# A change to a kernel

A Trainium2 kernel in raw Bass. Each change is traced through the code before it is run; then its result is given, and at the end why.

## The inputs

From the reference program:

~~~python
kernel_name = 'mk_perceiver_d2_seqx_r4_2c8ace'
~~~

The reference program's inputs, by name, type and shape:

~~~text
x: float32 [1, 128, 256]
ctx_768: float32 [1, 12544, 192]
mask_1x1xSxS2_bk0: bool [1, 1, 128, 12544]
L0_xattn_Wq: float32 [256, 256]
L0_xattn_bq: float32 [256]
L0_xattn_Wk: float32 [192, 256]
L0_xattn_bk: float32 [256]
L0_xattn_Wv: float32 [192, 256]
L0_xattn_bv: float32 [256]
L0_xattn_Wo: float32 [256, 256]
L0_xattn_bo: float32 [256]
L0_attn_Wk: float32 [64, 256]
L0_attn_Wv: float32 [64, 256]
L0_attn_Wq: float32 [64, 256]
L0_attn_Wg: float32 [1, 256]
L0_attn_bg: float32 [1]
L0_attn_Wo: float32 [256, 64]
L0_ffn_W1: float32 [1024, 256]
L0_ffn_b1: float32 [1024]
L0_ffn_W2: float32 [256, 1024]
L0_ffn_b2: float32 [256]
L1_xattn_ln_gamma: float32 [256]
L1_xattn_ln_beta: float32 [256]
L1_xattn_Wq: float32 [256, 1024]
L1_xattn_Wkv: float32 [192, 2048]
L1_xattn_Wo: float32 [1024, 256]
L1_xattn_bo: float32 [256]
L1_attn_Wq: float32 [256, 256]
L1_attn_Wk: float32 [256, 256]
L1_attn_Wv: float32 [256, 256]
L1_attn_Wo: float32 [256, 256]
L1_attn_alibi_slopes: float32 [16]
L1_attn_power: float32 [1]
L1_ffn_packed_weight: int32 [16384]
L1_ffn_weight_scale: float32 [1]
L1_ffn_bias: float32 [256]
~~~

## The kernel

This version passes the check below. Parts that the changes do not touch are left out, as marked.

~~~python
from contextlib import ExitStack
import numpy as np
import concourse.bass as bass
from concourse import mybir
F32 = mybir.dt.float32
F32R = mybir.dt.float32r
BF16 = mybir.dt.bfloat16
I32 = mybir.dt.int32
U8 = mybir.dt.uint8
ALU = mybir.AluOpType
ACT = mybir.ActivationFunctionType
AX_X = mybir.AxisListType.X
AX_XY = mybir.AxisListType.XY
P = 128
T = 128
C = 256
CKV = 192
S2 = 12544
H = 16
HQ = H * T
D0 = C // H
D1 = 64
INNER = H * D1
M0 = 64
FF = 4 * C
CH = 896
NCH = S2 // CH
TPC = CH // P
NB = CH // 2
HALVES = 2 * TPC
GROUPS = H // 2
NSUP = NCH // 2
WARM_UP = 14
CLAMP = 10000.0
EPS_LN = 1e-5
BIG = 1.0e30
K_ID, K_TRI, K_ONE, K_DIST, K_SEL, K_HEAD = 0, 128, 256, 384, 512, 640
K_PAR = 648
K_END = 650
R_BV0, R_BO0, R_B2, R_GAM, R_BET, R_BO1, R_FB = range(7)
W_AH, W_AL, W_BH, W_BL = range(4)
X_AH, X_AL, X_B = range(3)
PAIRS = [(W_AH, X_AH), (W_AL, X_AH), (W_AH, X_AL), (W_BH, X_B), (W_BL, X_B)]
KEYS_AT = [0, 1, 2, 3]
VALUES_AT = [4, 5, 6, 7, 8, 9, 10]
K_ORDER = [1 + sorted(KEYS_AT + VALUES_AT).index(u) for u in KEYS_AT]
V_ORDER = [1 + sorted(KEYS_AT + VALUES_AT).index(u) for u in VALUES_AT]
TURNS = ["x0", "o0", "x1", "x2", "x3", "x4", "o4", "x5"]
UNITS = 2 * H
SLOTS = 4
def pair_order(extra):
    order = []
    for h in range(H):
        order += [("above", h), ("base", h)] + extra.get(h, [])
    return order
FULL = pair_order({2: [("keys", 0)], 5: [("keys", 1)], 8: [("diff", 0)], 11: [("diff", 1)]})
LAST = pair_order({1: [("key0", 0)], 4: [("key0", 1)], 7: [("value0", 0)], 9: [("value0", 1)],
                   11: [("value0", 2)], 13: [("value0", 3)]})
def unit_bank(order, kind, i):
    return 2 * (order.index((kind, i)) % 4)
def turn(tag):
    return TURNS.index(tag) + 1
class Signals(dict):
    def __init__(self, nc, ctx):
        super().__init__()
        self.nc, self.ctx = nc, ctx
    def __missing__(self, name):
        self[name] = self.ctx.enter_context(self.nc.semaphore(name))
        return self[name]
def perceiver(nc, a, out):
    with ExitStack() as ctx:
        S = Signals(nc, ctx)
        def sb(name, shape, dt=F32):
            return ctx.enter_context(nc.sbuf_tensor(name, shape, dt))
        ps = ctx.enter_context(nc.psum_tensor("ps", [P, 8, 512], F32))
        raw = sb("raw", [P, 2, CH])
        ct = sb("ct", [P, 2, 3, CH], F32R)
        khl = sb("khl", [P, 2, 2, CH], F32R)
        ks = sb("ks", [P, 2 * GROUPS * CH], F32R)
# ... lines 80 to 87 left out
        oacc_flat = oacc[:, :, :].rearrange("p a q -> p (a q)")
        wk0 = sb("wk0", [P, 4, C], F32R)
        wv0 = sb("wv0", [P, 4, C], F32R)
        ffw = sb("ffw", [P, 4096])
# ... lines 92 to 100 left out
        x5 = khl[:, 0, :, :]
        scrap = v17[:, 0:1024].bitcast(BF16)
        stage = pr_flat[:, 0:SLOTS * CH].rearrange("p (i k n) -> p i k n", i=SLOTS, k=2)
        con = sb("con", [P, K_END])
        rows = sb("rows", [P, 7, C])
        x = sb("x", [P, C])
        xn = sb("xn", [P, C])
        xnT = sb("xnT", [P, 2, T])
        wq0 = sb("wq0", [P, 3, C])
        bk0 = sb("bk0", [P, 2])
        wo0 = sb("wo0", [P, 2, C])
        zero = sb("zero", [P, 512], BF16)
        selr = sb("selr", [P, P], F32R)
        neg = sb("neg", [P, T])
        st6 = sb("st6", [P, 6])
        mv = sb("mv", [P, 2])
        rstd = sb("rstd", [P, 1])
        expo = sb("expo", [P, 3])
        cm = sb("cm", [P, H])
        mx = sb("mx", [P, H])
        mhi = sb("mhi", [P, H], F32R)
        ml = sb("ml", [P, H, 32])
        peak = sb("peak", [P, 1])
        large = sb("large", [P, 1])
        clipf = sb("clipf", [1, 1], I32)
        cnt = sb("cnt", [P, 8])
        cf = sb("cf", [1, 2, 8])
        cq = sb("cq", [1, 8, NSUP])
        sup = sb("sup", [1, 2, 8], I32)
        wsum = sb("wsum", [P, 2])
        thr = sb("thr", [P, 4])
        pause2 = sb("pause2", [P, 2])
        pause = sb("pause", [P, 4])
        rl = sb("rl", [P, H])
        on = sb("on", [P, C])
        onT = sb("onT", [P, 2, T])
        a0w = sb("a0w", [P, 2, 3 * M0 + 1])
# ... lines 138 to 169 left out
        def bank(b, n=1):
            return ps[:, b:b + n, :].rearrange("p b n -> p (b n)")
# ... lines 172 to 174 left out
        def _(sp):
            def load(dst, src, name):
                sp.dma_start(dst, src).then_inc(S[name], 16)
            def carry_wait():
                sp.sem_inc(S["carried"], 1)
# ... lines 180 to 209 left out
            def load_sum0(c):
                sp.wait_ge(S["e0_lo"], c + 1)
                load(raw[:, 0, :], ctx_t[0:P, bass.ds(c * CH, CH)], "e0_raw")
                load(raw[0:64, 1, :], ctx_t[P:CKV, bass.ds(c * CH, CH)], "e0_raw")
                load(raw[64:P, 1, :], ctx_t[P:CKV, bass.ds(c * CH, CH)], "e0_raw")
            def stack_keys(c, b):
                sp.wait_ge(S["e0_klo"], 4 * c + 6)
                carry_wait()
                sp.wait_ge(S["e0_score"], HALVES * (c + 1))
                for slot, part in ((0, 0), (1, 0), (2, 1)):
                    for g in range(4):
                        sp.dma_start(ks_v[32 * slot:32 * slot + 32, b, g::4, :].bitcast(F32),
                                     khl[32 * g:32 * g + 32, part, :, :].bitcast(F32)
                                     ).then_inc(S[f"e0_keys{b}"], 16)
# ... lines 224 to 266 left out
            sp.wait_ge(S["stored"], 16)
        @block.gpsimd
        def _(pool):
            pool.sem_inc(S["e0_lo"], 1)
            pool.sem_inc(S["m1_negm"], 2)
            pool.sem_inc(S["e1_split"], 1)
            def carry_waits(at=2):
                nc.gpsimd.tensor_tensor(pause[:, at:at + 1], pause[:, 1:2], pause[:, 1:2], ALU.add)
            powers = [0]
            def power(x, exponent):
                powers[0] += 1
                pool.wait_ge(S["to_power"], powers[0])
                nc.gpsimd.tensor_tensor(x, x, exponent, ALU.pow).then_inc(S["power"], 1)
            nc.gpsimd.memset(expo[:, 0:1], -0.5).then_inc(S["expo"], 1)
            nc.gpsimd.memset(expo[:, 1:3], 0.5).then_inc(S["expo"], 1)
            nc.gpsimd.memset(pause[:, 1:2], 0.0).then_inc(S["expo"], 1)
            def load_max0(c):
                if c >= 2:
                    pool.wait_ge(S["m0_proj"], 2 * c + 2)
                pool.dma_start(ct[:, c % 2, X_AH, :], ctx_t[0:P, c * CH:(c + 1) * CH]).then_inc(S[f"m0_ct{c % 2}"], 16)
                pool.dma_start(ct[0:64, c % 2, X_B, :], ctx_t[P:CKV, c * CH:(c + 1) * CH]).then_inc(S[f"m0_ct{c % 2}"], 16)
            load_max0(0)
            load_max0(1)
            pool.wait_ge(S["expo"], 3)
            power(rstd[:, :], expo[:, 0:1])
            pool.wait_ge(S["power"], 1)
            nc.gpsimd.memset(ks[96:P, 4 * CH:k0_at - 8 * T].bitcast(F32), 1.0).then_inc(S["ks_ones"], 1)
            pool.wait_ge(S["ks_ones"], 1)
            def split_lo0(c, b):
                pool.wait_ge(S["e0_hi"], c + 1)
                pool.wait_ge(S["e0_lo"], c + 1)
                nc.gpsimd.tensor_tensor(ct[:, b, X_AL, :], raw[:, 0, :], ct[:, b, X_AH, :].bitcast(F32),
                                        ALU.subtract).then_inc(S["e0_alo"], 1)
                pool.wait_ge(S["e0_alo"], c + 1)
                nc.gpsimd.tensor_tensor(ct[64:P, b, X_B, :], raw[64:P, 1, :],
                                        ct[64:P, b, X_B, :].bitcast(F32), ALU.subtract
                                        ).then_inc(S["e0_lo"], 1)
            for c in range(2, NCH):
                load_max0(c)
            split_lo0(0, 0)
            pool.wait_ge(S["e0_lo"], 2)
            pool.wait_ge(S["m0_head"], UNITS * NSUP)
            nc.gpsimd.memset(ks[96:P, 0:4 * CH].bitcast(F32), 1.0).then_inc(S["ks_ones"], 1)
            pool.wait_ge(S["ks_ones"], 2)
            split_lo0(1, 1)
            pool.wait_ge(S["e0_lo"], 3)
            pool.wait_ge(S["m0_ml"], 1)
            nc.gpsimd.memset(ks[96:P, k0_at - 8 * T:].bitcast(F32), 1.0).then_inc(S["ks_ones"], 1)
            pool.wait_ge(S["ks_ones"], 3)
            with pool.Fori(2, NCH, 2) as c:
# ... lines 317 to 321 left out
            for n in range(4):
                w, k = ffw[:, 1024 * n:1024 * n + 1024], n // 2
                nc.gpsimd.tensor_scalar(wraw_flat, w, thr[:, 2 + k:3 + k], None, ALU.is_lt
                                        ).then_inc(S["tern"], 1)
                nc.gpsimd.tensor_scalar(w, w, thr[:, k:k + 1], None, ALU.is_gt).then_inc(S["tern"], 1)
                pool.wait_ge(S["tern"], 3 * n + 2)
                nc.gpsimd.tensor_tensor(w, w, wraw_flat, ALU.subtract).then_inc(S["tern"], 1)
                pool.wait_ge(S["tern"], 3 * n + 3)
            power(rstd[:, :], expo[:, 0:1])
# ... lines 331 to 333 left out
            pool.wait_ge(S["power"], 5)
            nc.gpsimd.memset(x5[64:96, :, :].bitcast(F32), 1.0).then_inc(S["x5_ones"], 1)
            pool.wait_ge(S["x5_ones"], 1)
            nc.gpsimd.memset(nm[:, :], 0.0).then_inc(S["sums_zero"], 1)
            pool.wait_ge(S["sums_zero"], 1)
            pool.wait_ge(S["e0_proj"], 11 * NCH + 22)
            nc.gpsimd.memset(ct[64:P, :, X_B, :].bitcast(F32), 0.0).then_inc(S["xb_zero"], 1)
            pool.wait_ge(S["xb_zero"], 1)
            pool.wait_ge(S["skips"], 1)
            total = pool.value_load(sup[0:1, 1, NSUP:NSUP + 1], min_val=0, max_val=NSUP)
            with pool.Fori(0, NSUP) as n:
                with pool.If(total - n > 0):
                    for b in range(2):
# ... lines 347 to 349 left out
                        carry_waits()
                        nc.gpsimd.tensor_scalar(negm[:, b, :], mq[:, b, :], 1.0, BIG, ALU.subtract,
                                                ALU.mult).then_inc(S["m1_negm"], 1)
            pool.wait_ge(S["m1_negm"], 2 * total + 2)
            carry_waits(3)
            with pool.Fori(0, NSUP) as n:
                with pool.If(total - n > 0):
                    for b in range(2):
# ... lines 358 to 363 left out
                        zeros = lambda rows: pause[0:rows, 1:2].to_broadcast([rows, CH])
                        nc.gpsimd.tensor_tensor(ct[:, b, X_AH, :], raw[:, 0, :], zeros(P), ALU.add
                                                ).then_inc(S["e1_hi"], 1)
                        nc.gpsimd.tensor_tensor(ct[:, b, X_B, :], raw[:, 1, :], zeros(P), ALU.add
                                                ).then_inc(S["e1_hi"], 1)
                        nc.gpsimd.tensor_tensor(x5[0:64, b, :], raw[0:64, 1, :], zeros(64), ALU.add
                                                ).then_inc(S["e1_hi"], 1)
                        pool.wait_ge(S["e1_hi"], 4 * g + 3)
                        nc.gpsimd.tensor_tensor(ct[:, b, X_AL, :], raw[:, 0, :],
                                                ct[:, b, X_AH, :].bitcast(F32), ALU.subtract
                                                ).then_inc(S["e1_hi"], 1)
                        pool.wait_ge(S["e1_hi"], 4 * g + 4)
                        nc.gpsimd.tensor_tensor(ct[64:P, b, X_B, :], raw[64:P, 1, :],
                                                ct[64:P, b, X_B, :].bitcast(F32), ALU.subtract
                                                ).then_inc(S["e1_split"], 1)
            power(rstd[:, :], expo[:, 0:1])
            power(rstd[:, :], expo[:, 0:1])
        @block.scalar
        def _(act):
# ... lines 383 to 386 left out
            act.sem_inc(S["e1_v"], 1)
            def transposed(tag, src, dst):
                act.wait_ge(S["turned"], turn(tag))
                nc.scalar.copy(dst, src).then_inc(S["turned_sb"], 1)
            def xnT_copy(tag):
                transposed(tag, ps[:, 0, 0:2 * T], xnT[:, :, :].rearrange("p k t -> p (k t)"))
            act.wait_ge(S["ld_wkv0"], 48)
            for w, i in ((wk0, 0), (wv0, 1)):
                nc.scalar.copy(w[:, W_AH, :], wraw[:, i, 0, :])
                last = nc.scalar.copy(w[:, W_BH, :], wraw[:, i, 1, :])
            last.then_inc(S["w0_hi"], 1)
            xnT_copy("x0")
            def base_keys(s, t):
                if t == 0:
                    act.wait_ge(S["m0_head"], UNITS * s)
                act.wait_ge(S["m0_proj"], 4 * s + t + 5)
                at = unit_bank(FULL, "keys", t) if s > 0 else 4 + 2 * t
                nc.scalar.activation(kn[s % 2][:, 0, t, :].rearrange("p (k n) -> p k n", k=2), ps[:, at:at + 2, 0:NB],
                                     ACT.Identity, bias=bk0[:, t:t + 1]).then_inc(S["m0_keys"], 1)
            def split_hi0(c, b):
                act.wait_ge(S["e0_raw"], 48 * (c + 1))
                act.wait_ge(S["e0_proj"], 11 * c + 11)
                nc.scalar.copy(ct[:, b, X_AH, :], raw[:, 0, :])
                nc.scalar.copy(ct[:, b, X_B, :], raw[:, 1, :]).then_inc(S["e0_hi"], 1)
            def above_base(s, h):
                at = unit_bank(FULL if s < NSUP - 1 else LAST, "above", h)
                act.wait_ge(S["m0_head"], UNITS * s + 2 * h + 1 + UNITS)
                act.wait_ge(S["m0_red"], H * s + h - SLOTS + 1 + H)
                nc.scalar.activation(stage[:, h % SLOTS], ps[:, at:at + 2, 0:NB], ACT.Relu
                                     ).then_inc(S["m0_staged"], 1)
            for t in range(2):
                base_keys(0, t)
            for s in range(NSUP - 1):
                for h in range(H):
                    above_base(s, h)
                    if h in (3, 6):
                        base_keys(s + 1, (3, 6).index(h))
                    if h == 8 and s == NSUP - 2:
                        act.wait_ge(S["m0_proj"], 4 * (NSUP - 1) + 6)
                        split_hi0(0, 0)
                if s == 4:
                    act.wait_ge(S["ld_ffw"], 32)
                    for k in range(2):
                        nc.scalar.activation(scrap, ffw[:, 2048 * k:2048 * k + 2048], ACT.Abs,
                                             accum_out=wsum[:, k:k + 1]).then_inc(S["wsum"], 1)
                        act.wait_ge(S["wsum"], k + 1)
            def key_block_hi(c, i, proj, stacked):
                t, n = i // 2, i % 2
                act.wait_ge(S["e0_proj"], proj)
                if stacked is not None and i == 0:
                    act.wait_ge(S[stacked[0]], stacked[1])
                nc.scalar.activation(khl[:, 0, t, n * NB:(n + 1) * NB], ps[:, 5 + i % 2, 0:NB], ACT.Identity,
                                     bias=bk0[:, t:t + 1]).then_inc(S["e0_khi"], 1)
            for h in range(H):
                above_base(NSUP - 1, h)
                if h in (2, 5):
                    t = (2, 5).index(h)
                    at = unit_bank(LAST, "key0", t)
                    act.wait_ge(S["e0_proj"], 22 + 2 * t + 2)
                    nc.scalar.activation(khl[:, 0, t, :].rearrange("p (k n) -> p k n", k=2), ps[:, at:at + 2, 0:NB],
                                         ACT.Identity, bias=bk0[:, t:t + 1]).then_inc(S["e0_khi"], 2)
            act.wait_ge(S["m0_proj"], 4 * NSUP + 4)
            split_hi0(1, 1)
            act.wait_ge(S["m0_row"], 1)
            nc.scalar.copy(qs[96:P, :], bank(0, 4)[96:P, :]).then_inc(S["qs_max"], 1)
            for k in range(2):
                act.wait_ge(S["nm_row"], k + 1)
                nc.scalar.copy(nm[:, 1024 * k:1024 * k + 1024], bank(2 * k, 2)).then_inc(S["nm"], 1)
            def chunk0(c, b, i2, keys, split):
                for u in range(HALVES):
                    g = HALVES * c + u
                    act.wait_ge(S["e0_ok"], g + 1)
                    act.wait_ge(S["e0_pv"], g + 11)
                    nc.scalar.activation(pr[:, (HALVES * b + u) % 4, :], bank(2 * (u % 2), 2), ACT.Exp
                                         ).then_inc(S["e0_exp"], 1)
                    if keys and u - 1 in KEYS_AT:
                        i = KEYS_AT.index(u - 1)
                        key_block_hi(c + 1, i, 22 + 11 * (c + 1) + K_ORDER[i], (f"e0_keys{b}", 192 * (i2 + 1)))
                    if split and u == 9:
                        split_hi0(c + 2, b)
            with act.Fori(0, (NCH - 2) // 2) as i2:
                for b in range(2):
                    chunk0(2 * i2 + b, b, i2, True, True)
            chunk0(NCH - 2, 0, NSUP - 1, True, False)
            chunk0(NCH - 1, 1, NSUP - 1, False, False)
            act.wait_ge(S["e0_pv"], HALVES * NCH + 14)
            nc.scalar.copy(oacc[:, :, :].rearrange("p a q -> p (a q)"), ps[:, 4, :]).then_inc(S["o0_read"], 1)
            def onT_copy(tag):
                transposed(tag, ps[:, 0, 0:2 * T], onT[:, :, :].rearrange("p k t -> p (k t)"))
# ... lines 476 to 493 left out
            nc.scalar.copy(wv1[:, W_AH, :], wv1raw[:, 0, :])
            nc.scalar.copy(wv1[:, W_BH, :], wv1raw[:, 1, :]).then_inc(S["wv1_hi"], 1)
            xnT_copy("x3")
            for i in range(2):
# ... lines 498 to 505 left out
            with act.Fori(0, NSUP) as n:
                with act.If(total - n > 0):
                    for b in range(2):
                        g = 2 * n + b
                        act.wait_ge(S["m1_raw"], 32 * (g + 1))
                        act.wait_ge(S["m1_head"], H * g + H)
                        nc.scalar.copy(ct[:, b, X_AH, :], raw[:, 0, :])
                        nc.scalar.copy(ct[0:64, b, X_B, :], raw[0:64, 1, :]).then_inc(S["m1_split"], 1)
            act.wait_ge(S["m1_row"], 1)
            nc.scalar.copy(asp[64:96, 3, :], bank(0, 4)[64:96, :]).then_inc(S["a5_max"], 1)
# ... lines 516 to 542 left out
                nc.scalar.activation(pr[:, k, :], pr[:, k, :], ACT.Exp, scale=slp[:, H:H + 1]
                                     ).then_inc(S["sa_exp"], 1)
            onT_copy("o4")
            xnT_copy("x5")
        @block.vector
        def _(dve):
            V = nc.vector
            steps = [0]
            def link(ins):
                steps[0] += 1
                ins.then_inc(S["dve_step"], 1)
                dve.wait_ge(S["dve_step"], steps[0])
            powers = [0]
            def on_pool(what):
                powers[0] += 1
                dve.sem_inc(S["to_power"], 1)
                dve.wait_ge(S["power"], powers[0])
            dve.sem_inc(S["m0_red"], H)
            dve.sem_inc(S["m0_merge"], 1)
            dve.sem_inc(S["m0_diff"], 2)
            dve.sem_inc(S["e0_v"], 1)
            dve.sem_inc(S["e0_klo"], 2)
            dve.sem_inc(S["m1_red"], 32)
            dve.sem_inc(S["m1_merge"], 1)
            dve.sem_inc(S["e1_masked"], 28)
            dve.sem_inc(S["e1_sum"], 4)
            def layernorm(tag):
                link(V.bn_stats(st6[:, :], x[:, :]))
                link(V.bn_aggr(mv[:, :], st6[:, :]))
                link(V.tensor_scalar(rstd[:, :], mv[:, 1:2], EPS_LN, None, ALU.add))
                on_pool("rstd")
                steps[0] += 1
                V.tensor_scalar(xn[:, :], x[:, :], mv[:, 0:1], rstd[:, 0:1], ALU.subtract, ALU.mult
                                ).then_inc(S["dve_step"], 1)
                dve.wait_ge(S["dve_step"], steps[0])
            def normed(tag):
                layernorm(tag)
                dve.sem_inc(S["to_turn"], 1)
            def add_to_x(src, row=None):
                if row is not None:
                    link(V.tensor_tensor(x[:, :], x[:, :], rows[:, row, :], ALU.add))
                link(V.tensor_tensor(x[:, :], x[:, :], src, ALU.add))
            dve.wait_ge(S["ld_x"], 16)
            normed("x0")
            V.memset(zero[:, :], 0.0).then_inc(S["zero"], 1)
            V.memset(mx[:, :], -3.0e38).then_inc(S["mx0"], 1)
            V.memset(ml[:, :, :], 0.0).then_inc(S["ml0"], 1)
            dve.wait_ge(S["ld_wkv0"], 48)
            dve.wait_ge(S["w0_hi"], 1)
            for w, i in ((wk0, 0), (wv0, 1)):
                V.tensor_tensor(w[:, W_AL, :], wraw[:, i, 0, :], w[:, W_AH, :].bitcast(F32), ALU.subtract)
                last = V.tensor_tensor(w[:, W_BL, :], wraw[:, i, 1, :], w[:, W_BH, :].bitcast(F32),
                                       ALU.subtract)
            last.then_inc(S["w0_lo"], 1)
# ... lines 597 to 604 left out
                                       ALU.mult)
            last.then_inc(S["qn"], 1)
            for t in range(2):
                qt = xn[:, t * T:(t + 1) * T]
                link(V.tensor_tensor(qp_raw[:, t], qt.unsqueeze(1).to_broadcast([P, 2, T]),
                                     con[:, K_PAR:K_PAR + 2].unsqueeze(2).to_broadcast([P, 2, T]), ALU.mult))
            link(V.tensor_copy(qp[:, 0], qp_raw))
            link(V.tensor_tensor(qp[:, 1], qp_raw, qp[:, 0].bitcast(F32), ALU.subtract))
            dve.sem_inc(S["qp"], 1)
            dve.wait_ge(S["mx0"], 1)
            def key_differences(s, t, buf, at):
                dve.wait_ge(S["m0_head"], UNITS * s)
                dve.wait_ge(S["m0_keys"], 2 * s + t + 1)
                dve.wait_ge(S["m0_proj"], 4 * s + t + 7)
                V.scalar_tensor_tensor(kn[buf][:, 1, t, :].rearrange("p (k n) -> p k n", k=2), ps[:, at:at + 2, 0:NB],
                                       bk0[:, t:t + 1],
                                       kn[buf][:, 0, t, :].rearrange("p (k n) -> p k n", k=2).bitcast(F32),
                                       ALU.add, ALU.subtract).then_inc(S["m0_diff"], 1)
            def head_max(s, h, order=FULL):
                at = unit_bank(order, "base", h)
                dve.wait_ge(S["m0_head"], UNITS * s + 2 * h + 2 + UNITS)
                dve.wait_ge(S["m0_staged"], H * s + h + 1 + H)
                V.memset(pause2[:, h % 2:h % 2 + 1], 0.0)
                nc.vector.tensor_tensor_reduce(
                    out=stage[:, h % SLOTS], in0=ps[:, at:at + 2, 0:NB], in1=stage[:, h % SLOTS],
                    scale=1.0, scalar=-3.0e38, op0=ALU.add, op1=ALU.max,
                    accum_out=cm[:, h:h + 1]).then_inc(S["m0_red"], 1)
            def merge_max0(s):
                dve.wait_ge(S["m0_red"], H * s + 2 * H)
                V.tensor_tensor(mx[:, :], mx[:, :], cm[:, :], ALU.max).then_inc(S["m0_merge"], 1)
            def any_kept(s):
                if s == 0:
                    dve.wait_ge(S["ld_mask"], 16)
                V.tensor_reduce(cnt[:, s:s + 1], mflat4[:, CH // 2 * s:CH // 2 * (s + 1)], AX_X, ALU.max
                                ).then_inc(S["mask_any"], 1)
            def pair_max0(s, buf, masks=False):
                dve.wait_ge(S["m0_merge"], s + 1)
                for h in range(H):
                    head_max(s, h)
                    if h in (9, 12):
                        t = (9, 12).index(h)
                        key_differences(s + 1, t, 1 - buf, unit_bank(FULL, "diff", t))
                    if masks and 4 <= h < 4 + NSUP:
                        any_kept(h - 4)
                merge_max0(s)
            for t in range(2):
                key_differences(0, t, 0, 4 + 2 * t)
            pair_max0(0, 0, masks=True)
            with dve.Fori(1, NSUP - 2, 2) as s:
                for e in range(2):
                    pair_max0(s + e, 1 - e)
            pair_max0(NSUP - 2, 1)
            def key_block_lo(c, i):
                t, n = i // 2, i % 2
                dve.wait_ge(S["e0_khi"], 4 * c + i + 1)
                V.scalar_tensor_tensor(khl[:, 1, t, n * NB:(n + 1) * NB], ps[:, 5 + i % 2, 0:NB],
                                       bk0[:, t:t + 1], khl[:, 0, t, n * NB:(n + 1) * NB].bitcast(F32),
                                       ALU.add, ALU.subtract).then_inc(S["e0_klo"], 1)
            dve.wait_ge(S["wsum"], 2)
            V.memset(v17_v[:, 0, :, :, D0], 1.0).then_inc(S["v_ones"], 1)
            V.memset(v17_v[:, 1, :, :, D0], 1.0).then_inc(S["v_ones"], 1)
            dve.wait_ge(S["v_ones"], 2)
            dve.wait_ge(S["m0_merge"], NSUP)
            for h in range(H):
                head_max(NSUP - 1, h, LAST)
                if h in (2, 5):
                    t = (2, 5).index(h)
                    at = unit_bank(LAST, "key0", t)
                    dve.wait_ge(S["e0_khi"], 2 * t + 2)
                    V.scalar_tensor_tensor(khl[:, 1, t, :].rearrange("p (k n) -> p k n", k=2), ps[:, at:at + 2, 0:NB],
                                           bk0[:, t:t + 1],
                                           khl[:, 0, t, :].rearrange("p (k n) -> p k n", k=2).bitcast(F32),
                                           ALU.add, ALU.subtract).then_inc(S["e0_klo"], 2)
                if h in (8, 10, 12, 14):
                    i = (h - 8) // 2
                    at, t, k = unit_bank(LAST, "value0", i), 2 * i, min(2, TPC - 2 * i)
                    dve.wait_ge(S["e0_proj"], 22 + 4 + t + k)
                    for j in range(k):
                        last = V.tensor_copy(v17_v[:, 0, t + j, :, 0:D0],
                                             ps[:, at + j, 0:C].rearrange("p (h d) -> p h d", h=H))
                    last.then_inc(S["e0_v"], k)
            merge_max0(NSUP - 1)
            dve.wait_ge(S["m0_merge"], NSUP + 1)
            def minus_max(lo_name):
                link(V.tensor_scalar(mx[:, :], mx[:, :], -1.0, None, ALU.mult))
                link(V.tensor_copy(mhi[:, :], mx[:, :]))
                dve.wait_ge(S["ml0"], 1)
                link(V.tensor_copy(ml[:, :, 0], mhi[:, :].bitcast(F32)))
                link(V.tensor_tensor(ml[:, :, 1], mx[:, :], mhi[:, :].bitcast(F32), ALU.subtract))
                dve.sem_inc(S[lo_name], 1)
            link(V.tensor_scalar(mx[:, :], mx[:, :], CLAMP, -CLAMP, ALU.min, ALU.max))
            minus_max("m0_ml")
            link(V.tensor_reduce(peak[:, :], mx[:, :], AX_X, ALU.max, apply_absolute_value=True))
            link(V.tensor_scalar(large[:, :], peak[:, :], 0.9 * CLAMP, None, ALU.is_ge))
            dve.sem_inc(S["large"], 1)
            dve.wait_ge(S["sums_ps"], 1)
            link(V.tensor_scalar(clipf[:, :], ps[0:1, 4, 0:1], 0.5, None, ALU.is_gt))
            link(V.tensor_scalar(thr[:, 0:2], ps[:, 4, 2:4], 1.0 / (FF * C), EPS_LN, ALU.mult, ALU.add))
            link(V.tensor_scalar(thr[:, 2:4], thr[:, 0:2], -0.5, None, ALU.mult))
            link(V.tensor_scalar(thr[:, 0:2], thr[:, 0:2], 0.5, None, ALU.mult))
            link(V.tensor_scalar(cf[:, 0, 0:NSUP], ps[0:1, 4, 4:4 + NSUP], 1.0, None, ALU.min))
            dve.sem_inc(S["thr"], 1)
            clip = dve.value_load(clipf[0:1, 0:1], min_val=0, max_val=1)
            def value_tile(c, b, t, proj):
                dve.wait_ge(S["e0_proj"], proj)
                dve.wait_ge(S["e0_pv"], HALVES * c)
                V.tensor_copy(v17_v[:, b, t, :, 0:D0], ps[:, 7, 0:C].rearrange("p (h d) -> p h d", h=H)
                              ).then_inc(S["e0_v"], 1)
# ... lines 713 to 728 left out
            def unpack(s):
                link(V.tensor_scalar(enc[:, :, :], pk[:, :, :], 2 * s, 3, ALU.logical_shift_right,
                                     ALU.bitwise_and))
                link(V.tensor_scalar(wtf[:, :, 64 * s:64 * s + 64], enc[:, :, :], -1.0, fsc[:, 0:1], ALU.add,
                                     ALU.mult))
            def chunk0(c, b, nxt, side=False):
                for u in range(HALVES):
                    k = HALVES * c + u
                    if side and u == 0:
                        skip_table()
                        dve.wait_ge(S["ld_small"], 16 * 9)
# ... lines 740 to 742 left out
                        dve.sem_inc(S["nbg"], 1)
                    elif side and u in (1, 2, 3, 4):
                        unpack(u - 1)
                    z = u % 2
                    s = bank(2 * z, 2)
                    with dve.If(clip > 0):
# ... lines 749 to 751 left out
                        dve.wait_ge(S["clip_min"], k + 1)
                        V.scalar_tensor_tensor(s, nm[:, 1024 * z:1024 * z + 1024], -CLAMP, s, ALU.add, ALU.max
                                               ).then_inc(S["clip_max"], 1)
                        dve.wait_ge(S["clip_max"], k + 1)
# ... lines 756 to 805 left out
            for i in range(2):
                half = slice(4 * i, 4 * i + 4)
                dve.wait_ge(S["ff_h"], i + 1)
                link(V.tensor_tensor(hT[:, half], ps[:, 1 + i, :].rearrange("p (k t) -> p k t", k=4),
                                     b1c[:, half].unsqueeze(2).to_broadcast([P, 4, T]), ALU.add))
                V.tensor_scalar(hT[:, half], hT[:, half], 0.0, None, ALU.max).then_inc(S["ff_hsb"], 1)
            dve.wait_ge(S["y"], 3)
            add_to_x(ps[:, 3, 0:C], R_B2)
# ... lines 814 to 834 left out
            with dve.Fori(0, NSUP) as n:
                with dve.If(total - n > 0):
                    for b in range(2):
# ... lines 838 to 840 left out
                        for h in range(H):
# ... lines 842 to 844 left out
                            nc.vector.tensor_tensor_reduce(
# ... lines 846 to 848 left out
                                scale=1.0, scalar=-3.0e38, op0=ALU.add, op1=ALU.max,
                                accum_out=cm[:, h:h + 1]).then_inc(S["m1_red"], 1)
                        dve.wait_ge(S["m1_red"], H * g + H + 32)
                        V.tensor_tensor(mx[:, :], mx[:, :], cm[:, :], ALU.max).then_inc(S["m1_merge"], 1)
            dve.wait_ge(S["m1_merge"], 2 * total + 1)
            minus_max("m1_ml")
            dve.sem_inc(S["m1_end"], 1)
            def mask_and_sum(k, b, u):
                sl = pr[:, (HALVES * b + u) % 4, :].rearrange("p (h q) -> p h q", h=8)
                acc = nm[:, 1024 * (u % 2):1024 * (u % 2) + 1024]
                dve.wait_ge(S["e1_exp"], k + 3)
                V.tensor_tensor(sl, sl, mk[:, b, u // 2, :].unsqueeze(1).to_broadcast([P, 8, T]), ALU.mult
                                ).then_inc(S["e1_masked"], 1)
                dve.wait_ge(S["e1_masked"], k + 29)
                dve.wait_ge(S["e1_sum"], k + 4)
                V.tensor_tensor(acc, acc, pr[:, (HALVES * b + u) % 4, :], ALU.add).then_inc(S["e1_sum"], 1)
# ... lines 865 to 935 left out
            link(V.tensor_reduce(rstd[:, :], xn[:, :], AX_X, ALU.max, apply_absolute_value=True))
            link(V.tensor_scalar(rstd[:, :], rstd[:, :], 1e-5, None, ALU.max))
            link(V.reciprocal(rstd[:, :], rstd[:, :]))
            link(V.tensor_scalar(rstd[:, :], rstd[:, :], 127.0, None, ALU.mult))
            link(V.tensor_scalar(xn[:, :], xn[:, :], rstd[:, 0:1], None, ALU.mult))
            link(V.tensor_scalar(xn[:, :], xn[:, :], magic, magic, ALU.add, ALU.subtract))
            link(V.tensor_scalar(xn[:, :], xn[:, :], 127.0, -128.0, ALU.min, ALU.max))
            link(V.reciprocal(rstd[:, :], rstd[:, :]))
            link(V.tensor_scalar(xn[:, :], xn[:, :], rstd[:, 0:1], None, ALU.mult))
# ... lines 945 to 949 left out
        def _(pe):
# ... lines 951 to 960 left out
            def transposes(tag, src, b=0):
                pe.wait_ge(S["to_turn"], turn(tag))
                for k in range(2):
                    last = nc.tensor.transpose(ps[:, b, k * T:(k + 1) * T], src[:, k * P:(k + 1) * P], ident)
                last.then_inc(S["turned"], 1)
            def from_xT(dst, xT, w, name):
                for k in range(2):
                    last = mm(dst, xT[:, k, :], w[:, k, :], start=(k == 0), stop=(k == 1))
                last.then_inc(S[name], 1)
            pe.wait_ge(S["ld_con"], 16)
# ... lines 971 to 973 left out
            for t in range(2):
                dst = ps[:, 4, t * T:(t + 1) * T]
                for k in range(2):
                    mm(dst, wq0[:, k, t * P:(t + 1) * P], xnT[:, k, :], start=(k == 0), stop=False)
                last = mm(dst, wq0[0:1, 2, t * P:(t + 1) * P], ones[0:1, :], start=False, stop=True)
            last.then_inc(S["qs_ps"], 1)
            def slot_free(order, s, q):
                if s is None or q >= 4:
                    kind, i = order[q - 4]
                    back = 0
                else:
                    kind, i = FULL[len(FULL) + q - 4]
                    back = -1
                if kind == "above":
                    pe.wait_ge(S["m0_staged"], H * (s + back) + i + 1 + H)
                elif kind == "base":
                    pe.wait_ge(S["m0_red"], H * (s + back) + i + 1 + H)
                elif kind == "keys":
                    pe.wait_ge(S["m0_keys"], 2 * (s + 1 + back) + i + 1)
                elif kind == "diff":
                    pe.wait_ge(S["m0_diff"], 2 * (s + 1 + back) + i + 1 + 2)
                elif kind == "key0":
                    pe.wait_ge(S["e0_klo"], 2 * i + 2 + 2)
                elif kind == "value0":
                    pe.wait_ge(S["e0_v"], min(2 * i + 2, TPC) + 1)
            def project_max0(s, e, t, at):
                if t == 0:
                    pe.wait_ge(S[f"m0_ct{e}"], 32 * (s + 1))
                for n in range(2):
                    dst = ps[:, at + n, 0:NB]
                    mm(dst, wk0[:, W_AH, t * P:(t + 1) * P], ct[:, e, X_AH, n * NB:(n + 1) * NB],
                       start=True, stop=False)
                    last = mm(dst, wk0[0:64, W_BH, t * P:(t + 1) * P], ct[0:64, e, X_B, n * NB:(n + 1) * NB],
                              start=False, stop=True)
                last.then_inc(S["m0_proj"], 1)
            def head_scores(s, buf, kind, h, at):
                t = h // 8
                if h % 8 == 0 and kind == "above":
                    pe.wait_ge(S["m0_keys"], 2 * s + t + 1)
                    pe.wait_ge(S["m0_diff"], 2 * s + t + 3)
                for n in range(2):
                    last = mm(ps[:, at + n, 0:NB], qn[:, h, :],
                              kn[buf][:, 1 if kind == "above" else 0, t, n * NB:(n + 1) * NB],
                              start=True, stop=True)
                last.then_inc(S["m0_head"], 1)
            pe.wait_ge(S["w0_hi"], 1)
            pe.wait_ge(S["qn"], 1)
            for e in range(2):
                for t in range(2):
                    if e == 1:
                        pe.wait_ge(S["m0_keys"], t + 1)
                    project_max0(0, e, t, 4 + 2 * t)
            def pair_max0(s, buf, first=False):
                for q, (kind, i) in enumerate(FULL):
                    if first and q < 4:
                        if q >= 2:
                            pe.wait_ge(S["m0_diff"], q - 2 + 1 + 2)
                    else:
                        slot_free(FULL, s, q)
                    at = unit_bank(FULL, kind, i)
                    if kind in ("above", "base"):
                        head_scores(s, buf, kind, i, at)
                    else:
                        project_max0(s + 1, 0 if kind == "keys" else 1, i, at)
            pair_max0(0, 0, first=True)
            with pe.Fori(1, NSUP - 2, 2) as s:
                for e in range(2):
                    pair_max0(s + e, 1 - e)
            pair_max0(NSUP - 2, 1)
            def project0(c, b, i, at=5, emptied=1):
                t, n = i // 2, i % 2
                if i == 0:
                    pe.wait_ge(S["e0_lo"], c + 2)
                if emptied:
                    pe.wait_ge(S["e0_klo"], 4 * c + i + 1)
                dst = ps[:, at + i % 2, 0:NB]
                for j, (w, xx) in enumerate(PAIRS):
                    last = mm(dst, wk0[:, w, t * P:(t + 1) * P], ct[:, b, xx, n * NB:(n + 1) * NB],
                              start=(j == 0), stop=(j == 4))
                last.then_inc(S["e0_proj"], 1)
            def values0(c, b, t, bank=7, emptied=1):
                if emptied:
                    pe.wait_ge(S["e0_v"], TPC * c + t + emptied)
                for j, (w, xx) in enumerate(PAIRS):
                    last = mm(ps[:, bank, 0:C], ct[:, b, xx, t * P:(t + 1) * P], wv0[:, w, :],
                              start=(j == 0), stop=(j == 4))
                last.then_inc(S["e0_proj"], 1)
            def scores0(c, b, u):
                z, t = u % 2, u // 2
                pe.wait_ge(S["e0_exp"], HALVES * c + u + 1)
                for k in range(4):
                    gg = 4 * z + k
                    last = mm(ps[:, 2 * z + k // 2, (k % 2) * 256:(k % 2) * 256 + 256],
                              ks_v[:, b, gg, t * P:(t + 1) * P], qs[:, gg * 256:gg * 256 + 256],
                              start=True, stop=True)
                last.then_inc(S["e0_score"], 1)
            def weigh0(c, b, u):
                z, t = u % 2, u // 2
                pe.wait_ge(S["e0_exp"], HALVES * c + u + 3)
                pe.wait_ge(S["e0_v"], TPC * c + t + 2)
                for k in range(8):
                    h = 8 * z + k
                    j = h % 4
                    last = mm(ps[32 * j:32 * j + 17, 4, (h // 4) * T:(h // 4 + 1) * T],
                              v17_v[:, b, t, h, :], pr[:, (HALVES * b + u) % 4, k * T:(k + 1) * T],
                              start=False, stop=True, skip_group_check=True)
                last.then_inc(S["e0_pv"], 1)
            pe.wait_ge(S["w0_lo"], 1)
            for q, (kind, i) in enumerate(LAST):
                slot_free(LAST, NSUP - 1, q)
                at = unit_bank(LAST, kind, i)
                if kind == "key0":
                    for n in range(2):
# ... lines 1087 to 1114 left out
            def step0(c, b, u, nxt, last):
                if u + 1 < HALVES:
                    scores0(c, b, u + 1)
                elif not last:
                    scores0(c + 1, 1 - b, 0)
                if nxt and u in KEYS_AT:
                    project0(c + 1, 1 - b, KEYS_AT.index(u))
                if nxt and u in VALUES_AT:
                    values0(c + 1, 1 - b, VALUES_AT.index(u))
                if u > 0:
                    weigh0(c, b, u - 1)
            def round0(c, b, i2, nxt):
                for u in range(1, HALVES - 1):
                    step0(c, b, u, True, False)
                pe.wait_ge(S["ks_ones"], 3)
                pe.wait_ge(S[f"e0_keys{1 - b}"], 192 * (i2 + 1 + b))
                step0(c, b, HALVES - 1, True, False)
                step0(c + 1, 1 - b, 0, nxt, False)
                weigh0(c, b, HALVES - 1)
# ... lines 1134 to 1238 left out
            def scores1(g, b, u):
                z, t = u % 2, u // 2
                pe.wait_ge(S["e1_exp"], HALVES * g + u + 1)
                passes = [(ct[:, b, X_AH], 0), (ct[:, b, X_AH], 1), (ct[:, b, X_AL], 0), (ct[:, b, X_B], 2)]
                for j in range(2):
                    cols = slice(1024 * z + 512 * j, 1024 * z + 512 * j + 512)
                    for i, (xx, w) in enumerate(passes):
                        mm(ps[:, 2 * z + j, :], xx[:, t * P:(t + 1) * P], asp[:, w, cols],
                           start=(i == 0), stop=False)
                    last = mm(ps[:, 2 * z + j, :], x5[0:96, b, t * P:(t + 1) * P], asp[0:96, 3, cols],
                              start=False, stop=True)
                last.then_inc(S["e1_score"], 1)
            def values1(g, b, t):
                pe.wait_ge(S["e1_v"], TPC * g + t + 1)
                for j in range(2):
                    for i, (w, xx) in enumerate(PAIRS):
                        last = mm(ps[:, 6 + j, :], ct[:, b, xx, t * P:(t + 1) * P],
                                  wv1[:, w, 512 * j:512 * j + 512], start=(i == 0), stop=(i == 4))
                last.then_inc(S["e1_vps"], 1)
# ... lines 1258 to 1331 left out
def kernel(**inputs):
    import concourse.bacc as bacc
    from concourse.bass_utils import run_bass_kernel_spmd
    def at(name):
        return np.asarray(inputs[name])
    def row(v):
        return v.reshape(1, -1)
    def padded(w):
        return np.concatenate([w, w[P:CKV]], axis=0)
# ... lines 1341 to 1378 left out
    a = {k: nc.dram_tensor("in_" + k, v.shape, mybir.dt.from_np(v.dtype), kind="ExternalInput").ap()
         for k, v in feed.items()}
    out = nc.dram_tensor("out", (1, T, C), F32, kind="ExternalOutput").ap()
# ... lines 1382 to 1385 left out
~~~

## The check

Each version is built for the chip and then run in the instruction-level simulator with its race detector on. The run must end, and the outputs must be finite and agree with the reference within bounds. A version can fail by a data race, a semaphore race, a deadlock, NaN or inf, wrong values, a read of memory that it has not written, or a refusal by the build. The simulator fills memory that was never written with NaN and refuses most reads of bytes that still belong to an earlier tile. The race detector takes semaphore waits and drains, with what follows from them, as order. Queue order serves between TensorE's matmuls and transposes, except in the row-tile case below; on another engine it does not order a compute instruction's write after an earlier compute instruction's read, whatever the distance. It also counts as data races, when nothing orders them, two engines on one PSUM bank and 32-partition quadrant, reads included; two matmuls from different row tiles of one tiling mode into one bank and quadrant; and two Pool instructions in which different Q7 cores both read or both write the same 16 partitions, the cores being counted from each operand's start partition. A wait on an engine's compute instruction covers its earlier compute instructions. Most reads of SBUF or PSUM bytes last written under another tensor's name are refused, padding included.

## Change 1, to the kernel above

~~~diff
--- before.py
+++ after.py
@@ -116,7 +116,8 @@
         mv = sb("mv", [P, 2])
         rstd = sb("rstd", [P, 1])
         expo = sb("expo", [P, 3])
-        cm = sb("cm", [P, H])
+        cm2 = sb("cm2", [P, 2, H])
+        cm = cm2[:, 0, :]
         mx = sb("mx", [P, H])
         mhi = sb("mhi", [P, H], F32R)
         ml = sb("ml", [P, H, 32])
@@ -288,6 +289,8 @@
             load_max0(0)
             load_max0(1)
             pool.wait_ge(S["expo"], 3)
+            nc.gpsimd.memset(ct[64:P, :, X_B, :].bitcast(F32), 0.0).then_inc(S["ct_zero"], 1)
+            pool.wait_ge(S["ct_zero"], 1)
             power(rstd[:, :], expo[:, 0:1])
             pool.wait_ge(S["power"], 1)
             nc.gpsimd.memset(ks[96:P, 4 * CH:k0_at - 8 * T].bitcast(F32), 1.0).then_inc(S["ks_ones"], 1)
@@ -419,8 +422,8 @@
             for s in range(NSUP - 1):
                 for h in range(H):
                     above_base(s, h)
-                    if h in (3, 6):
-                        base_keys(s + 1, (3, 6).index(h))
+                    if h in (2, 5):
+                        base_keys(s + 1, (2, 5).index(h))
                     if h == 8 and s == NSUP - 2:
                         act.wait_ge(S["m0_proj"], 4 * (NSUP - 1) + 6)
                         split_hi0(0, 0)
@@ -439,8 +442,8 @@
                                      bias=bk0[:, t:t + 1]).then_inc(S["e0_khi"], 1)
             for h in range(H):
                 above_base(NSUP - 1, h)
-                if h in (2, 5):
-                    t = (2, 5).index(h)
+                if h in (1, 4):
+                    t = (1, 4).index(h)
                     at = unit_bank(LAST, "key0", t)
                     act.wait_ge(S["e0_proj"], 22 + 2 * t + 2)
                     nc.scalar.activation(khl[:, 0, t, :].rearrange("p (k n) -> p k n", k=2), ps[:, at:at + 2, 0:NB],
@@ -558,7 +561,7 @@
                 dve.sem_inc(S["to_power"], 1)
                 dve.wait_ge(S["power"], powers[0])
             dve.sem_inc(S["m0_red"], H)
-            dve.sem_inc(S["m0_merge"], 1)
+            dve.sem_inc(S["m0_merge"], 2)
             dve.sem_inc(S["m0_diff"], 2)
             dve.sem_inc(S["e0_v"], 1)
             dve.sem_inc(S["e0_klo"], 2)
@@ -620,7 +623,7 @@
                                        bk0[:, t:t + 1],
                                        kn[buf][:, 0, t, :].rearrange("p (k n) -> p k n", k=2).bitcast(F32),
                                        ALU.add, ALU.subtract).then_inc(S["m0_diff"], 1)
-            def head_max(s, h, order=FULL):
+            def head_max(s, buf, h, order=FULL):
                 at = unit_bank(order, "base", h)
                 dve.wait_ge(S["m0_head"], UNITS * s + 2 * h + 2 + UNITS)
                 dve.wait_ge(S["m0_staged"], H * s + h + 1 + H)
@@ -628,28 +631,29 @@
                 nc.vector.tensor_tensor_reduce(
                     out=stage[:, h % SLOTS], in0=ps[:, at:at + 2, 0:NB], in1=stage[:, h % SLOTS],
                     scale=1.0, scalar=-3.0e38, op0=ALU.add, op1=ALU.max,
-                    accum_out=cm[:, h:h + 1]).then_inc(S["m0_red"], 1)
-            def merge_max0(s):
+                    accum_out=cm2[:, buf, h:h + 1]).then_inc(S["m0_red"], 1)
+            def merge_max0(s, buf):
                 dve.wait_ge(S["m0_red"], H * s + 2 * H)
-                V.tensor_tensor(mx[:, :], mx[:, :], cm[:, :], ALU.max).then_inc(S["m0_merge"], 1)
+                V.tensor_tensor(mx[:, :], mx[:, :], cm2[:, buf, :], ALU.max).then_inc(S["m0_merge"], 1)
             def any_kept(s):
                 if s == 0:
                     dve.wait_ge(S["ld_mask"], 16)
                 V.tensor_reduce(cnt[:, s:s + 1], mflat4[:, CH // 2 * s:CH // 2 * (s + 1)], AX_X, ALU.max
                                 ).then_inc(S["mask_any"], 1)
-            def pair_max0(s, buf, masks=False):
+            def pair_max0(s, buf, first=False):
                 dve.wait_ge(S["m0_merge"], s + 1)
                 for h in range(H):
-                    head_max(s, h)
-                    if h in (9, 12):
-                        t = (9, 12).index(h)
+                    head_max(s, buf, h)
+                    if h == 2 and not first:
+                        merge_max0(s - 1, 1 - buf)
+                    if h in (8, 11):
+                        t = (8, 11).index(h)
                         key_differences(s + 1, t, 1 - buf, unit_bank(FULL, "diff", t))
-                    if masks and 4 <= h < 4 + NSUP:
+                    if first and 4 <= h < 4 + NSUP:
                         any_kept(h - 4)
-                merge_max0(s)
             for t in range(2):
                 key_differences(0, t, 0, 4 + 2 * t)
-            pair_max0(0, 0, masks=True)
+            pair_max0(0, 0, first=True)
             with dve.Fori(1, NSUP - 2, 2) as s:
                 for e in range(2):
                     pair_max0(s + e, 1 - e)
@@ -666,25 +670,27 @@
             dve.wait_ge(S["v_ones"], 2)
             dve.wait_ge(S["m0_merge"], NSUP)
             for h in range(H):
-                head_max(NSUP - 1, h, LAST)
-                if h in (2, 5):
-                    t = (2, 5).index(h)
+                head_max(NSUP - 1, 0, h, LAST)
+                if h == 2:
+                    merge_max0(NSUP - 2, 1)
+                if h in (1, 4):
+                    t = (1, 4).index(h)
                     at = unit_bank(LAST, "key0", t)
                     dve.wait_ge(S["e0_khi"], 2 * t + 2)
                     V.scalar_tensor_tensor(khl[:, 1, t, :].rearrange("p (k n) -> p k n", k=2), ps[:, at:at + 2, 0:NB],
                                            bk0[:, t:t + 1],
                                            khl[:, 0, t, :].rearrange("p (k n) -> p k n", k=2).bitcast(F32),
                                            ALU.add, ALU.subtract).then_inc(S["e0_klo"], 2)
-                if h in (8, 10, 12, 14):
-                    i = (h - 8) // 2
+                if h in (7, 9, 11, 13):
+                    i = (h - 7) // 2
                     at, t, k = unit_bank(LAST, "value0", i), 2 * i, min(2, TPC - 2 * i)
                     dve.wait_ge(S["e0_proj"], 22 + 4 + t + k)
                     for j in range(k):
                         last = V.tensor_copy(v17_v[:, 0, t + j, :, 0:D0],
                                              ps[:, at + j, 0:C].rearrange("p (h d) -> p h d", h=H))
                     last.then_inc(S["e0_v"], k)
-            merge_max0(NSUP - 1)
-            dve.wait_ge(S["m0_merge"], NSUP + 1)
+            merge_max0(NSUP - 1, 0)
+            dve.wait_ge(S["m0_merge"], NSUP + 2)
             def minus_max(lo_name):
                 link(V.tensor_scalar(mx[:, :], mx[:, :], -1.0, None, ALU.mult))
                 link(V.tensor_copy(mhi[:, :], mx[:, :]))
@@ -1003,7 +1009,7 @@
                     dst = ps[:, at + n, 0:NB]
                     mm(dst, wk0[:, W_AH, t * P:(t + 1) * P], ct[:, e, X_AH, n * NB:(n + 1) * NB],
                        start=True, stop=False)
-                    last = mm(dst, wk0[0:64, W_BH, t * P:(t + 1) * P], ct[0:64, e, X_B, n * NB:(n + 1) * NB],
+                    last = mm(dst, wk0[:, W_BH, t * P:(t + 1) * P], ct[:, e, X_B, n * NB:(n + 1) * NB],
                               start=False, stop=True)
                 last.then_inc(S["m0_proj"], 1)
             def head_scores(s, buf, kind, h, at):
@@ -1018,6 +1024,7 @@
                 last.then_inc(S["m0_head"], 1)
             pe.wait_ge(S["w0_hi"], 1)
             pe.wait_ge(S["qn"], 1)
+            pe.wait_ge(S["ct_zero"], 1)
             for e in range(2):
                 for t in range(2):
                     if e == 1:
~~~

### Trace

1. The diff in order.
   - `cm` becomes a view of `cm2 [P, 2, H]`, plane 0.
   - Pool gets an early memset of `ct[64:P, :, X_B, :]` with `ct_zero`, and waits on it.
   - ACT moves `base_keys` to h 2, 5 and the last pair's key0 copies to h 1, 4.
   - The `m0_merge` offset goes from 1 to 2.
   - `head_max` writes `cm2[:, buf, h]`, and `merge_max0(s-1, 1-buf)` runs after head 2 of pair s.
   - `key_differences` moves to h 8, 11. The last pair's DVE key and value copies move to 1, 4 and 7, 9, 11, 13. The final wait becomes NSUP + 2.
   - `project_max0` contracts over 128 partitions for the B pass, and PE waits `ct_zero` once.

2. `cm` view. The m1 code uses `cm[:, h:h+1]` and `cm[:, :]`, and both are legal on the [P, 16] view. Its last m0-phase reader is `merge_max0(6, 0)`, followed by `dve.wait_ge(S["m0_merge"], NSUP + 2)`, so the later m1 writes are ordered. Growth is 64 bytes per partition.

3. Pool memset, core rule. Its output starts at partition 64, so the checker pairs different cores with those partitions than it does for a start at 0. The earlier Pool compute writes are the three memsets on `expo` and `pause`, closed by `pool.wait_ge(S["expo"], 3)`. The next compute is `power`, behind `pool.wait_ge(S["ct_zero"], 1)`. The Trainium skill's GPSIMD page asks for such a completion wait where a Pool instruction reads partitions that a different core wrote in the preceding Pool instruction. The two loads in flight write `ct[0:64, ..., X_B]` and X_AH, which share no bytes with partitions 64..127 of X_B.

4. Who else touches `ct[64:P, b, X_B]`? PE now reads it in `project_max0`, and its first read follows PE's `ct_zero` wait. ACT's `split_hi0(0, 0)` overwrites it. Is it after the last matmul read? `m0_proj` starts at 4, as `m0_proj >= 4s+t+5` with s=t=0 shows. ACT waits `4*(NSUP-1)+6` = 30, which is 26 projections: 24 for pairs 0..5 plus the two e=0 ones of pair 6. That closes b=0. `split_hi0(1, 1)` waits 32, all 28 projections. That closes b=1. `load_max0` for c >= 2 writes only partitions 0..63 of X_B.

5. Values of the wider pass. `wk0[64:P, W_BH]` is written by `nc.scalar.copy(w[:, W_BH, :], wraw[:, i, 1, :])` over all partitions, from weights padded by `np.concatenate([w, w[P:CKV]])`, hence finite. PE waits `w0_hi`. Finite weights times zeros add nothing. The operands have 128 partitions each. The bitcast memset is the form used for `xb_zero`, and the product goes to fp32 PSUM. Whether an unprinted alias shares those `ct` bytes early lies in left-out lines; no printed line shows one.

6. Merge counts, NSUP = 7. Pair s starts with `m0_merge >= s + 1`.
   - Pair 0: needs 1, offset gives 2.
   - Pair 1: needs 2, no merge required; it writes plane 1, which is unused so far. After head 2, merge(0, plane 0) makes 3.
   - Pair 2 (buf 0): needs 3, so merge 0 has read plane 0 before it is rewritten. After head 2, merge(1, plane 1) makes 4.
   - Pair 5 (buf 1): needs 6 = 2 + merges 0..3. Merge 3 read plane 1, so this is exact. Its own h==2 does merge(4, plane 0), giving 7.
   - Last pair: `dve.wait_ge(S["m0_merge"], NSUP)` = 7 covers merge 4, the reader of plane 0. After head 2, merge(5, plane 1) makes 8.
   - Final merge(6, 0) makes 9 = NSUP + 2. No merge is lost or repeated.

7. Read after write for merges. `merge_max0(s-1)` waits `m0_red >= H*(s-1)+2*H`. For s=1 this is 32 = offset 16 + 16 heads, all of pair 0. The column writes of the older plane are complete. `mx` from the preceding merge: pair s's opening wait covers merge s-2. The case of concern is merge 6 after merge 5, with no `m0_merge` wait between. Merge 6 waits `m0_red >= 128`, head 15 of the last pair, issued after merge 5; a wait on an engine's compute instruction covers its earlier compute instructions. It is ordered. The first read of `mx` follows the `mx0` wait.

8. FULL positions: a_h, b_h alternate, keys0 at q=6, keys1 at 13, diff0 at 20, diff1 at 27; 36 units. Can ACT after above 2 wait forever for keys0? PE at q=6 needs a1 staged (done), q=5 needs b0 reduced, which DVE can do from staged 0. For keys1 after above 5: q=13 needs a4, q=12 needs b3, q=10 needs keys0, already issued by ACT. DVE heads up to 3 need only stages 0..3, and the merge at h 2 waits on finished reductions. There is no cycle.

9. DVE diff0 after head 8: b8 is q=19 and diff0 is q=20, needing a7 staged; ACT's stage-slot waits for heads 7 and 8 ask for reductions 3 and 4. diff1 after head 11: q=27 needs a10 staged, q=26 needs b9 reduced, q=24 needs diff0, already issued. Middle trip s=3: `m0_diff` for diff0 waited by PE is 2*4+0+1+2 = 11, and DVE has raised 2+8+1 = 11 then. `base_keys(s+1)` still waits `m0_head >= 32(s+1)`, offset 32 plus pairs 0..s-1, so the older readers of that `kn` buffer are finished.

10. LAST positions: key0 at 4 and 11, values at 18, 23, 28, 33. ACT after above 1 waits q=4, which needs a0 only, besides the chunk-0 split begun in pair 5. Before q=4, PE needs only pair 5's tail units. DVE after head 1 (q=3) waits `e0_khi >= 2`, given by ACT. After head 4 (q=10), key 1 at q=11 needs a3; q=8 needs key 0, already emptied. Values: i = (7-7)/2 .. (13-7)/2 = 0..3, k = 2, 2, 2, 1; DVE waits 28, 30, 32, 33 on `e0_proj`, after b7 (17), b9 (22), b11 (27), b13 (32), each directly before its value unit. b11 at 27 reuses v1's slot, emptied after head 9. b15 at 37 reuses v3's slot, emptied after head 13. Nothing circular appears. Part of the PE loop is left out, but the diff does not alter it.

11. PSUM banks. Each slot of two banks holds one unit with one reader, and PE re-enters only after `slot_free` on that unit's own semaphore. Moving readers earlier leaves these gates intact: `m0_keys`, `m0_staged`, `m0_diff`, `e0_klo` and `e0_v` are separate, each raised by one engine. No two engines meet in a bank.

12. Weighing: no fault was found. The riskiest new access is the reuse of `cm2` planes with the late merge, closed by `dve.wait_ge(S["m0_merge"], s + 1)` against offset 2. Next is PE's read of `ct[64:P, b, X_B]`, closed by `ct_zero` before it and the `m0_proj` waits ahead of `split_hi0`. The forecast is a pass, with leftover risk in unprinted aliases of `ct`.

Verdict before the run: it passes the check (chance of passing: 89 in 100).

### Result

The version passed the check. It also gave the right result on a Trainium2 chip.

## Why change 1 passed

A near version failed with a data race:

~~~text
RaceCondition: Serialization hazard (Pool instruction with Q7 core 4 writing SBUF partitions 64-79 then Pool instruction with Q7 core 0 writing SBUF partitions 64-79): the earlier instruction is Pool instruction #7 and engine Pool is only synchronized with Pool instructions through #4 when the current instruction issues; two Q7 cores both reading, or both writing, the same 16 SBUF partitions at the same time can corrupt data and hang the Pool engine (seen on trn2 hardware). Make the Pool engine wait for the earlier instruction's completion before it issues the current one.
Earlier instruction:
[cut]
~~~

From that version to this one:

~~~diff
--- before.py
+++ after.py
@@ -289,7 +289,7 @@
             load_max0(0)
             load_max0(1)
+            pool.wait_ge(S["expo"], 3)
             nc.gpsimd.memset(ct[64:P, :, X_B, :].bitcast(F32), 0.0).then_inc(S["ct_zero"], 1)
             pool.wait_ge(S["ct_zero"], 1)
-            pool.wait_ge(S["expo"], 3)
             power(rstd[:, :], expo[:, 0:1])
             pool.wait_ge(S["power"], 1)
~~~

The easiest place to break was the new Pool memset of `ct[64:P, :, X_B, :]`. The three memsets before it on Pool, two on `expo` and one on `pause[:, 1:2]`, start at partition 0, so core 4 writes partitions 64-79. The new one starts at 64, so core 0 writes those partitions. The bytes differ, but the rule forbids two Q7 cores writing the same 16 partitions at the same time. The message states that rule and the check repeats it.

`pool.wait_ge(S["expo"], 3)` stands before the memset here, and all three earlier memsets raise `expo`, so they have finished. `pool.wait_ge(S["ct_zero"], 1)` then separates the memset from `power`, which starts at 0 again.

In the near version the `expo` wait stood after the memset. Its message reports core 4 writing, then core 0 writing, partitions 64-79, with Pool synchronized only through #4 and the earlier instruction at #7. The earlier one is likely the `pause` memset, the last of the three; the shown text does not name it.

The later merge also holds. `dve.wait_ge(S["m0_merge"], s + 1)` against an offset of 2 covers merges 0 to s-2, so the `cm2` plane that pair s rewrites has been read.

The trace in hindsight. Step 3 decided it: start 64 against start 0, closed by the `expo` and `ct_zero` waits. Step 12 ranked the `cm2` planes as riskier, yet the near version broke at step 3's place.

Step 11 is false: "Each slot of two banks holds one unit with one reader". A `key0` unit has two, ACT's activation and then DVE's `scalar_tensor_tensor`; `dve.wait_ge(S["e0_khi"], 2 * t + 2)` orders them, and PE reuses the slot on `e0_klo`.

Left-out lines carried part of step 4 (the `m0_proj` offset of 4, inferred), step 5 (that `padded` feeds this weight, aliases of `ct`) and step 10 (part of the PE loop). The pass settles in the simulator the doubts about early aliases, deadlock and finite padded weights; the chip gave the right result too.

To carry over. When a Pool instruction is added whose operand starts at another partition than its neighbours', count the Q7 cores from each start and check that a completion wait stands before and after it, even if the bytes are disjoint.
